# A change to a kernel

A Trainium2 kernel in raw Bass. Each change is traced through the code before it is run; then its result is given, and at the end why.

## The inputs

From the reference program:

~~~python
kernel_name = 'mk_xattn_ffn_d4_seqx_r4_33b433'
~~~

The reference program's inputs, by name, type and shape:

~~~text
x: float32 [2, 1024, 256]
ctx_1024: float32 [2, 77, 256]
mask_BxS2_bk0: bool [2, 77]
mask_BxS2_bf0: bool [2, 77]
mask_BxSxS2_bk0: bool [2, 1024, 77]
L0_xattn_ln_x_w: float32 [256]
L0_xattn_ln_x_b: float32 [256]
L0_xattn_ln_l_w: float32 [256]
L0_xattn_ln_l_b: float32 [256]
L0_xattn_Wq: float32 [256, 512]
L0_xattn_Wkv: float32 [256, 1024]
L0_xattn_q_scale: float32 [64]
L0_xattn_k_scale: float32 [64]
L0_xattn_Wo: float32 [512, 256]
L0_xattn_ln_o_w: float32 [256]
L0_xattn_ln_o_b: float32 [256]
L0_ffn_Wg: float32 [256, 8]
L0_ffn_W1: float32 [8, 256, 512]
L0_ffn_W2: float32 [8, 512, 256]
L1_xattn_Wq: float32 [256, 256]
L1_xattn_bq: float32 [256]
L1_xattn_Wk: float32 [256, 256]
L1_xattn_bk: float32 [256]
L1_xattn_Wv: float32 [256, 256]
L1_xattn_bv: float32 [256]
L1_xattn_Wo: float32 [256, 256]
L1_xattn_bo: float32 [256]
L1_ffn_ln1_g: float32 [256]
L1_ffn_ln1_b: float32 [256]
L1_ffn_w_qkv: float32 [256, 768]
L1_ffn_b_qkv: float32 [768]
L1_ffn_w_o: float32 [256, 256]
L1_ffn_b_o: float32 [256]
L1_ffn_ln2_g: float32 [256]
L1_ffn_ln2_b: float32 [256]
L1_ffn_gate_w: float32 [256, 8]
L1_ffn_gate_b: float32 [8]
L1_ffn_W1: float32 [8, 256, 1024]
L1_ffn_b1: float32 [8, 1024]
L1_ffn_W2: float32 [8, 1024, 256]
L1_ffn_b2: float32 [8, 256]
L2_xattn_Wq: float32 [256, 256]
L2_xattn_Wkv: float32 [512, 256]
L2_xattn_Wo: float32 [256, 256]
L2_xattn_nbias: float32 [1]
L2_ffn_gate_w: float32 [8, 256]
L2_ffn_gate_b: float32 [8]
L2_ffn_w1: float32 [8, 256, 1024]
L2_ffn_b1: float32 [8, 1024]
L2_ffn_w2: float32 [8, 1024, 256]
L2_ffn_b2: float32 [8, 256]
L3_xattn_Wq: float32 [256, 256]
L3_xattn_Wkv: float32 [512, 256]
L3_ffn_w_gate: float32 [704, 256]
L3_ffn_w_up: float32 [704, 256]
L3_ffn_w_down: float32 [256, 704]
~~~

## The kernel

This version passes the check below. Parts that the changes do not touch are left out, as marked.

~~~python
from contextlib import ExitStack
import numpy as np
import concourse.bass as bass
from concourse import mybir
ALU = mybir.AluOpType
ACT = mybir.ActivationFunctionType
AX = mybir.AxisListType
F32 = mybir.dt.float32
F32R = mybir.dt.float32r
BF16 = mybir.dt.bfloat16
I32 = mybir.dt.int32
U32 = mybir.dt.uint32
U8 = mybir.dt.uint8
P = 128
B, S, D = 2, 1024, 256
T = B * S
NT = T // P
BT = S // P
DC = D // P
KV = 77
# ... lines 21 to 38 left out
        done = self.stack.__exit__(*exc)
        Stage.retired = Stage.retired + self.semaphores
        return done
    def sb(self, name, shape, dt=F32):
        return self.stack.enter_context(self.nc.sbuf_tensor(f"{self.name}_{name}", shape, dt))
# ... lines 44 to 119 left out
def layer_norm(nc, core, name, rows_out=None, second_eps=None, gain=None, shift=None,
               source=None):
# ... lines 122 to 228 left out
def cross_attention(nc, core, name, wq, wk, wv, transposed, wo=None, bq=None, bk=None, bv=None, bo=None,
                    key_mask=None, pair_mask=None, nbias=None):
    soft = pair_mask is None
    SC = HD16 ** -0.5
    PARTS = B * DC
    QUAD = 4
    SIDE = P // QUAD
    QUADS = 2 * PARTS
    STEPS = 2 * QUADS
# ... lines 238 to 240 left out
    with Stage(nc, name) as st:
# ... lines 242 to 250 left out
        qT = st.sb("qT", [P, PARTS, S])
        probs = st.sb("probs", [KV, 2, QUAD, 512])
        sums = st.sb("sums", [P, 2, 2, 512])
# ... lines 254 to 257 left out
        if soft:
            q16 = st.sb("q16", [P, PARTS, S], BF16)
            k16 = st.sb("k16", [P, PARTS, 2, KV], BF16)
            one_row = st.sb("one_row", [P, 2])
            minus_max = st.sb("minus_max", [P, NT, BLOCK])
            q_half = st.sb("q_half", [P, 2, S])
        else:
            positive = st.sb("positive", [KV, 2, 2, 512])
            barred = st.sb("barred", [P, NT, KV])
            barredT = st.sb("barredT", [KV, B, S], BF16)
# ... lines 268 to 321 left out
        def _(pool):
# ... lines 323 to 331 left out
            for n in range(2 * PARTS):
                m, g = n // DC, n % DC
                part, x = DC * (m * 512 // S) + g, m * 512 % S
                pool.wait_ge(q_copied, n + 1)
                pool.tensor_copy(q16[:, part, x:x + 512], qT[:, part, x:x + 512]).then_inc(narrowed, 1)
        @block.tensor
        def _(pe):
# ... lines 339 to 359 left out
            def queries(m):
                for g in range(DC):
# ... lines 362 to 364 left out
                    elif n < 4:
# ... lines 366 to 372 left out
            def peak(job):
# ... lines 374 to 378 left out
                for g in range(DC):
                    for r in (2 * two, 2 * two + 1):
                        rows = slice(SIDE * r, SIDE * (r + 1))
                        done = pe.matmul(banks[:, 4 + r, 2 * g * KV:2 * (g + 1) * KV],
                                         q16[rows, DC * b + g, s * P:(s + 1) * P],
                                         k16[rows, DC * b + g, :, :], start=True, stop=(key_mask is None),
                                         tile_position=(SIDE * r, 0))
                        if key_mask is not None:
                            done = pe.matmul(banks[:, 4 + r, 2 * g * KV:2 * (g + 1) * KV], ones16[rows, :],
                                             mask_rows[rows, b, 0:2, :], start=False, stop=True,
                                             tile_position=(SIDE * r, 0))
# ... lines 390 to 420 left out
            def score(t):
# ... lines 422 to 425 left out
                for two in range(2):
                    if t:
                        pe.wait_ge(probs_done if soft else score_read, 2 * (t - 1) + two + 1)
                    for r in (2 * two, 2 * two + 1):
                        rows = slice(SIDE * r, SIDE * (r + 1))
                        now = q_half[rows, quad % 2, x:x + 512] if soft else qT[rows, part, x:x + 512]
                        done = pe.matmul(banks[0:KV, r, :], k_half[rows, odd, part, :], now, start=True, stop=soft,
                                         tile_position=(SIDE * r, 0))
# ... lines 434 to 441 left out
            def value(t):
# ... lines 443 to 446 left out
                for r, n in enumerate(heads_of(quad)):
                    done = pe.matmul(sums_ps[r * SIDE:(r + 1) * SIDE, t % 2, :], v_wide[:, n, :],
                                     probs[:, t % 2, r, :], start=True, stop=True, tile_position=(0, r * SIDE))
# ... lines 450 to 462 left out
            for t in range(STEPS):
# ... lines 464 to 466 left out
                if t % 2 == 0 and t + 2 < STEPS and soft:
# ... lines 468 to 470 left out
            value(STEPS - 1)
# ... lines 472 to 494 left out
        def _(act):
# ... lines 496 to 506 left out
            for n in range(2 * PARTS):
                m, g = n // DC, n % DC
                part, x = DC * (m * 512 // S) + g, m * 512 % S
# ... lines 510 to 521 left out
            for t in range(STEPS):
# ... lines 523 to 541 left out
            copy(STEPS - 1)
# ... lines 543 to 550 left out
        def _(dve):
# ... lines 552 to 557 left out
            after(dve.tensor_reduce(parity[:], core.head_mask[:].rearrange("p (r x) -> p x r", x=2), AX.X, ALU.add))
            if soft:
                after(dve.tensor_reduce(one_row[:], core.ident[:].rearrange("p (r x c) -> p c x r", x=2, c=HD16)[:, 0, :, :],
                                        AX.X, ALU.add))
# ... lines 562 to 575 left out
            for x in range(2):
                if soft:
                    after(dve.tensor_scalar(k16[:, :, x, :], kT[:], parity[:, x:x + 1], None, ALU.mult))
# ... lines 579 to 596 left out
            if soft:
                dve.wait_ge(cleared, 5 if key_mask is not None else 3)
                for job in range(JOBS):
# ... lines 600 to 602 left out
                    dve.tensor_reduce(goal[:, 2 * two:2 * two + 2, :],
                                      banks[:, 4 + 2 * two:6 + 2 * two, 0:QUAD * KV].rearrange(
                                          "p r (n k) -> p r n k", k=KV), AX.X, ALU.max,
# ... lines 606 to 637 left out
            for t in range(STEPS):
                if t % 2 == 0 and t + 2 < STEPS and soft:
# ... lines 640 to 666 left out
def gate(nc, core, name, routing, w, transposed, bias, kind, probs_out=None):
    SIDE = P // 4
    with Stage(nc, name) as st:
# ... lines 670 to 690 left out
        def chain(eng, sem, at=0):
            count = [at]
# ... lines 693 to 712 left out
        def _(pe):
# ... lines 714 to 720 left out
            for c in range(DC):
                for q in range(4):
                    done = pe.matmul(logitsT_ps[q * SIDE:(q + 1) * SIDE, :], w_sb[:, c, :],
                                     core.xT[:, c, q * 512:(q + 1) * 512], start=(c == 0), stop=(c == DC - 1),
                                     tile_position=(0, q * SIDE))
# ... lines 726 to 741 left out
        def _(dve):
# ... lines 743 to 755 left out
            if kind != "pair_softmax":
                after(dve.tensor_reduce(pick[:], score[:], AX.X, ALU.max))
# ... lines 758 to 760 left out
                after(dve.tensor_reduce(pick[:], work[:], AX.X, ALU.add))
# ... lines 762 to 766 left out
            for k in range(2):
                top_k = top[:, k, :].unsqueeze(2).to_broadcast(wide)
                after(dve.tensor_reduce(top[:, k, :], score[:], AX.X, ALU.max))
                after(dve.tensor_tensor(work[:], score[:], top_k, ALU.is_equal))
                after(dve.tensor_tensor(work[:], work[:], offset[:], ALU.mult))
                after(dve.tensor_reduce(pick[:], work[:], AX.X, ALU.min))
# ... lines 773 to 783 left out
def choose_for_experts(nc, core, name, probs, chosen):
    CAP = T // E
    BITS = 30
    with Stage(nc, name) as st:
# ... lines 788 to 833 left out
        def _(dve):
            STEPS = 4
# ... lines 836 to 841 left out
            with dve.Fori(0, BITS) as k:
                now = bit[:, bass.ds(k, 1)].to_broadcast([P, E])
                dve.tensor_tensor(candidate[:], least[:], now, ALU.bitwise_or).then_inc(step, 1)
                dve.wait_ge(step, STEPS * k + 1)
                dve.tensor_tensor(reached[:], probs[:], candidate[:].bitcast(F32).unsqueeze(1).to_broadcast([P, NT, E]),
                                  ALU.is_ge).then_inc(step, 1)
                dve.wait_ge(step, STEPS * k + 2)
                dve.tensor_reduce(of_partition[:], reached[:].rearrange("p t e -> p e t"), AX.X,
                                  ALU.add).then_inc(summed, 1)
                dve.wait_ge(counted, k + 1)
                dve.scalar_tensor_tensor(out=enough[:], in0=count_ps[:, 0:E], scalar=float(CAP), in1=now,
                                         op0=ALU.is_ge, op1=ALU.mult).then_inc(step, 1)
                dve.wait_ge(step, STEPS * k + 3)
                dve.tensor_tensor(least[:], least[:], enough[:], ALU.bitwise_or).then_inc(step, 1)
                dve.wait_ge(step, STEPS * k + 4)
            dve.sem_inc(least_ready, 1)
            dve.wait_ge(least_turned, 1)
            dve.tensor_copy(smallest_sb[:], least_ps[:, 0:1]).then_inc(step, 1)
            n = STEPS * BITS + 1
            dve.wait_ge(step, n)
            smallest = smallest_sb[:, 0:1]
            dve.tensor_scalar(rank[:], probsT[:], smallest, None, ALU.is_gt, ALU.add,
                              accum_out=count[:]).then_inc(step, 1)
            dve.tensor_scalar(hit[:], probsT[:], smallest, None, ALU.is_equal).then_inc(step, 1)
            dve.wait_ge(step, n + 2)
            dve.tensor_scalar(rest[:], count[:], -1.0, float(CAP), ALU.mult, ALU.add).then_inc(step, 1)
            dve.tensor_tensor_scan(rank[:], hit[:], zeros[:], 0.0, ALU.add, ALU.add).then_inc(step, 1)
            dve.wait_ge(step, n + 4)
            dve.scalar_tensor_tensor(out=hit[:], in0=rank[:], scalar=rest[:, 0:1], in1=hit[:], op0=ALU.is_le,
                                     op1=ALU.mult).then_inc(step, 1)
            dve.wait_ge(step, n + 5)
            dve.scalar_tensor_tensor(out=hit[:], in0=probsT[:], scalar=smallest, in1=hit[:], op0=ALU.is_gt,
                                     op1=ALU.add).then_inc(found, 1)
            dve.wait_ge(back_done, 1)
            dve.tensor_copy(chosen[:], back).then_inc(chosen_done, 1)
            dve.wait_ge(chosen_done, 1)
def pick_expert(nc, name, probs, chosen, routing):
    wide = [P, NT, E]
    with Stage(nc, name) as st:
        score = st.sb("score", wide)
        offset = st.sb("offset", wide)
        work = st.sb("work", wide)
        top = routing.top[:, 0, :]
        free = st.sb("free", [P, NT])
        offset_done, step = st.sem("offset_done"), st.sem("step")
        block = st.block()
        @block.gpsimd
        def _(pool):
            pool.iota(offset[:], pattern=[[0, NT], [1, E]], base=-E, channel_multiplier=0,
                      allow_small_or_imprecise_dtypes=True).then_inc(offset_done, 1)
        @block.vector
        def _(dve):
            n = 0
            def after(ins):
                nonlocal n
                ins.then_inc(step, 1)
                n += 1
                dve.wait_ge(step, n)
            def over_experts(x):
                return x[:].unsqueeze(2).to_broadcast(wide)
            after(dve.tensor_reduce(free[:], chosen[:], AX.X, ALU.max))
            after(dve.tensor_scalar(free[:], free[:], -1.0, 1.0, ALU.mult, ALU.add))
            after(dve.tensor_tensor(chosen[:], chosen[:], over_experts(free), ALU.add))
            after(dve.tensor_scalar(work[:], chosen[:], 2.0, -2.0, ALU.mult, ALU.add))
            after(dve.tensor_tensor(score[:], probs[:], work[:], ALU.add))
            after(dve.tensor_reduce(top, score[:], AX.X, ALU.max))
            after(dve.tensor_tensor(work[:], score[:], top.unsqueeze(2).to_broadcast(wide), ALU.is_equal))
            dve.wait_ge(offset_done, 1)
            after(dve.tensor_tensor(work[:], work[:], offset[:], ALU.mult))
            after(dve.tensor_reduce(free[:], work[:], AX.X, ALU.min))
            after(dve.tensor_tensor(routing.hot[:, 0, :, :], offset[:], over_experts(free), ALU.is_equal))
class HeadSpec:
    def __init__(self, heads, width, keys, scale, dtype, peak_rows, peak_row, split, q_units):
        self.heads, self.width, self.keys, self.scale, self.dtype = heads, width, keys, scale, dtype
        self.peak_rows, self.peak_row, self.split = peak_rows, peak_row, split
        self.n = B * heads
        self.chunks = -(-keys // P)
        self.q_units = q_units
        self.unit = S // q_units
        self.units = self.chunks * q_units
    def chunk_rows(self, c):
        return min(P, self.keys - c * P)
def pair_attention(nc, core, name, spec, qT, kT, q16, k16, mask_bias, values):
    HW, KEYS, CHUNKS, SC = spec.width, spec.keys, spec.chunks, spec.scale
    WC = spec.heads // 2
    PAIRS = B * WC
# ... lines 928 to 949 stand in the diff
    for t in range(STEPS + 4):
# ... lines 951 to 959 stand in the diff
    for t in range(-1, STEPS + 4):
        for item in work_at[t]:
            number[item] = count
            reader = "scalar" if item[0] == WEIGH else "vector"
            seen[reader] += 1
            reads.append((reader, seen[reader]))
            count += 1
# ... lines 967 to 973 stand in the diff
        probs = st.sb("probs", [P, SLOTS_OF_PROBS, 2, 512])
        by_vector, by_pool = (core.xT[:, x, :].rearrange("p (v r s) -> p v r s", v=2, r=2) for x in range(2))
        weights = st.sb("weights", [P, 512])
        compact = st.sb("compact", [P, 2, 2, 4])
        inverse = st.sb("inverse", [P, 2, 2, 4])
        spread = st.sb("spread", [P, 2, 512])
        weights_dram = nc.dram_tensor(f"{name}_inverse_rows", [2, 2, 512], F32, kind="Internal").ap()
        score_ps = st.ps("score_ps", [P, 2, 2, 512])
        sums_ps = st.ps("sums_ps", [P, 512])
        shared_ps = st.ps("shared_ps", [P, BANKS, 512])
        high_ones = st.sem("high_ones")
        prepared, ones_done = st.sem("prepared"), st.sem("ones_done")
        shared_done, shared_read, weights_copied = st.sem("shared_done"), st.sem("shared_read"), st.sem("weights_copied")
        minus_ready, high_done, max_ready = st.sem("minus_ready"), st.sem("high_done"), st.sem("max_ready")
        max_loaded = [st.sem(f"max_loaded{u}") for u in range(2)]
        score_done, exp_done, value_done = st.sem("score_done"), st.sem("exp_done"), st.sem("value_done")
        vector_added, pool_added = st.sem("vector_added"), st.sem("pool_added")
        sums_copied, compact_loaded = st.sem("sums_copied"), st.sem("compact_loaded")
        inverted, stored = st.sem("inverted"), st.sem("stored")
        spread_loaded = [st.sem(f"spread_loaded{u}") for u in range(2)]
        scaled = st.sem("scaled")
        block = st.block()
        def queries(t):
            g, half, _ = parts(t)
            b, c = place(g)
            return c, slice(b * S + half * 512, b * S + (half + 1) * 512)
        @block.sync
        def _(sp):
            def load_max(g):
                sp.wait_ge(max_ready, g + 1)
                for r in range(2):
                    for part in range(2):
                        row = HW * r + part
                        sp.dma_start(max_rows[row:row + 1, g % 2, :].bitcast(F32),
                                     max_parts[r * BT:(r + 1) * BT, part, :].bitcast(F32)).then_inc(max_loaded[g % 2], 16)
            def invert(w):
                v = w % 2
                sp.wait_ge(weights_copied, w + 1)
                for r in range(2):
                    sp.dma_start(compact[:, v, r, :], weights[HW * r:HW * r + 1, :]).then_inc(compact_loaded, 16)
                sp.wait_ge(inverted, w + 1)
                if w >= 2:
                    sp.wait_ge(spread_loaded[v], 32 * (w // 2))
                sp.dma_start(weights_dram[v, :, :].rearrange("r (p j) -> p r j", j=4), inverse[:, v, :, :]).then_inc(stored, 16)
                sp.wait_ge(stored, 16 * (w + 1))
                if w >= 2:
                    sp.wait_ge(scaled, w - 1)
                for r in range(2):
                    sp.dma_start(spread[HW * r:HW * (r + 1), v, :],
                                 weights_dram[v, r:r + 1, :].to_broadcast([HW, 512])).then_inc(spread_loaded[v], 16)
            sp.wait_ge(prepared, 2)
            for t in range(-1, STEPS + 4):
                for item in work_at[t]:
                    if item[0] == TURN:
                        load_max(item[1])
                    elif item[0] == WEIGH:
                        invert(item[1])
        @block.gpsimd
        def _(pool):
            pool.memset(ones[:], 1.0).then_inc(ones_done, 1)
            def add(t):
                g, half, c = parts(t)
                w = HALVES * g + half
                i = BY_POOL.index(c)
                pool.wait_ge(exp_done, t + 1)
                total = by_pool[:, w % 2, :, :]
                if i == 1:
                    if w >= 2:
                        pool.wait_ge(vector_added, VECTOR_ADDS * (w - 1))
                    first = probs[:, (t - c + BY_POOL[0]) % SLOTS_OF_PROBS, :, :]
                else:
                    pool.wait_ge(pool_added, POOL_ADDS * w + i - 1)
                    first = total
                pool.tensor_tensor(total, first, probs[:, t % SLOTS_OF_PROBS, :, :], ALU.add).then_inc(pool_added, 1)
            def scale(w):
                v = w % 2
                c, to = queries(w * CHUNKS)
                pool.wait_ge(spread_loaded[v], 32 * (w // 2 + 1))
                pool.wait_ge(sums_copied, w + 1)
                pool.tensor_tensor(qT[:, c, to], qT[:, c, to], spread[:, v, :], ALU.mult).then_inc(scaled, 1)
            for t in range(STEPS):
                g, half, c = parts(t)
                if c in BY_POOL[1:]:
                    add(t)
                if c == 7 and t >= CHUNKS:
                    scale(t // CHUNKS - 1)
            scale(HALVES * PAIRS - 1)
            pool.wait_ge(scaled, HALVES * PAIRS)
        @block.tensor
        def _(pe):
            def free(used):
                if used >= BANKS:
                    reader, n = reads[used - BANKS]
                    pe.wait_ge(weights_copied if reader == "scalar" else shared_read, n)
            def share(item):
                used = number[item]
                bank = shared_ps[:, used % BANKS, :]
                free(used)
# ... lines 1072 to 1080 stand in the diff
                    pe.transpose(bank[0:2 * BT, 0:P], minus_max[:], core.ident[:]).then_inc(shared_done, 1)
                else:
                    w = item[1]
                    pe.wait_ge(vector_added, VECTOR_ADDS * (w + 1))
                    for r in range(2):
                        done = pe.matmul(bank[HW * r:HW * (r + 1), :], ones[:, 0:HW], by_vector[:, w % 2, r, :],
                                         start=True, stop=True, tile_position=(0, HW * r))
                    done.then_inc(shared_done, 1)
            def score(t):
                g, half, chunk = parts(t)
                b, c = place(g)
                rows = spec.chunk_rows(chunk)
                if t % PER == 0:
                    pe.wait_ge(max_loaded[g % 2], 64 * (g // 2 + 1))
                if t >= 2:
                    pe.wait_ge(exp_done, t - 1)
                for r in range(2):
                    of = slice(HW * r, HW * (r + 1))
                    pe.matmul(score_ps[0:rows, t % 2, r, :], ones2[of, 0:rows], max_rows[of, g % 2, half * 512:(half + 1) * 512],
                              start=True, stop=False, tile_position=(HW * r, 0))
                for r in range(2):
                    of = slice(HW * r, HW * (r + 1))
                    done = pe.matmul(score_ps[0:rows, t % 2, r, :], kT[of, c, b, chunk * P:chunk * P + rows],
                                     qT[of, c, queries(t)[1]], start=False, stop=True, tile_position=(HW * r, 0))
                done.then_inc(score_done, 1)
            def value(t):
                g, half, chunk = parts(t)
                b, c = place(g)
                rows = spec.chunk_rows(chunk)
                pe.wait_ge(exp_done, t + 1)
                if chunk == 0 and t:
                    pe.wait_ge(sums_copied, t // CHUNKS)
                for r in range(2):
                    done = pe.matmul(sums_ps[HW * r:HW * (r + 1), :], values[0:rows, b * spec.heads + 2 * c + r, chunk, :],
                                     probs[0:rows, t % SLOTS_OF_PROBS, r, :], start=(chunk == 0), stop=(chunk == CHUNKS - 1),
                                     tile_position=(0, HW * r))
                done.then_inc(value_done, 1)
            pe.wait_ge(ones_done, 1)
            pe.wait_ge(prepared, 2)
            for item in work_at[-1]:
                share(item)
            for t in range(STEPS):
                score(t)
                for item in work_at[t]:
                    share(item)
                if t:
                    value(t - 1)
            value(STEPS - 1)
            for t in range(STEPS, STEPS + 4):
                for item in work_at[t]:
                    share(item)
        @block.scalar
        def _(act):
            def copy(w):
                act.wait_ge(value_done, CHUNKS * (w + 1))
                c, to = queries(w * CHUNKS)
                act.activation(qT[:, c, to], sums_ps[:], ACT.Copy).then_inc(sums_copied, 1)
            def take(item):
                w, used = item[1], number[item]
                act.wait_ge(shared_done, used + 1)
                if w:
                    act.wait_ge(compact_loaded, 32 * w)
                act.activation(weights[:], shared_ps[:, used % BANKS, :], ACT.Copy).then_inc(weights_copied, 1)
            act.wait_ge(prepared, 2)
            for t in range(STEPS + 4):
                if t < STEPS:
                    g, half, chunk = parts(t)
                    rows = spec.chunk_rows(chunk)
                    act.wait_ge(score_done, t + 1)
                    if t >= SLOTS_OF_PROBS:
                        past = t - SLOTS_OF_PROBS
                        w, c = past // CHUNKS, past % CHUNKS
                        act.wait_ge(value_done, past + 1)
                        if c in BY_POOL:
                            act.wait_ge(pool_added, POOL_ADDS * w + max(BY_POOL.index(c), 1))
                        else:
                            act.wait_ge(vector_added, VECTOR_ADDS * w + max(BY_VECTOR.index(c), 1))
                    if chunk == CHUNKS - 1:
                        act.activation(probs[0:rows, t % SLOTS_OF_PROBS, :, :], score_ps[0:rows, t % 2, :, :], ACT.Exp,
                                       scale=SC, bias=mask_bias[0:rows, place(g)[0]:place(g)[0] + 1]).then_inc(exp_done, 1)
                    else:
                        act.activation(probs[:, t % SLOTS_OF_PROBS, :, :], score_ps[:, t % 2, :, :], ACT.Exp,
                                       scale=SC).then_inc(exp_done, 1)
                if t % CHUNKS == 0 and t:
                    copy(t // CHUNKS - 1)
                for item in work_at[t]:
                    if item[0] == WEIGH:
                        take(item)
        @block.vector
        def _(dve):
            def take(item):
                used = number[item]
                bank = shared_ps[:, used % BANKS, :]
                n = reads[used][1]
                if item[0] == PEAK:
                    _, g, s, x, r = item
# ... lines 1177 to 1184 stand in the diff
                        dve.tensor_reduce(minus_max[:], part_max[:, g % 2, :, :, :].rearrange("p r s x -> p (r s) x"),
                                          AX.X, ALU.max, negate=True).then_inc(minus_ready, 1)
                else:
                    g = item[1]
                    rows = bank[0:2 * BT, 0:P]
                    dve.wait_ge(shared_done, used + 1)
                    if g:
                        dve.wait_ge(max_loaded[(g - 1) % 2], 64 * ((g - 1) // 2 + 1))
                    if g >= 2:
                        dve.wait_ge(score_done, PER * (g - 1))
                    dve.tensor_copy(max_parts[:, 0, :], rows).then_inc(high_done, 1)
                    dve.wait_ge(high_done, g + 1)
                    dve.tensor_tensor(max_parts[:, 1, :], rows, max_parts[:, 0, :].bitcast(F32),
                                      ALU.subtract).then_inc(shared_read, 1)
                    dve.wait_ge(shared_read, n)
                    dve.sem_inc(max_ready, 1)
            def add(t):
                g, half, c = parts(t)
                w = HALVES * g + half
                i = BY_VECTOR.index(c)
                rows = spec.chunk_rows(c)
                dve.wait_ge(exp_done, t + 1)
                total = by_vector[0:rows, w % 2, :, :]
                if i == 1:
                    if w >= 2:
                        dve.wait_ge(shared_done, number[WEIGH, w - 2] + 1)
                    first = probs[0:rows, (t - c + BY_VECTOR[0]) % SLOTS_OF_PROBS, :, :]
                else:
                    dve.wait_ge(vector_added, VECTOR_ADDS * w + i - 1)
                    first = total
                dve.tensor_tensor(total, first, probs[0:rows, t % SLOTS_OF_PROBS, :, :], ALU.add).then_inc(vector_added, 1)
            def merge(w):
                dve.wait_ge(pool_added, POOL_ADDS * (w + 1))
                dve.wait_ge(vector_added, VECTOR_ADDS * w + VECTOR_ADDS - 1)
                total = by_vector[:, w % 2, :, :]
                dve.tensor_tensor(total, total, by_pool[:, w % 2, :, :], ALU.add).then_inc(vector_added, 1)
            def invert(w):
                dve.wait_ge(compact_loaded, 32 * (w + 1))
                if w >= 2:
                    dve.wait_ge(stored, 16 * (w - 1))
                dve.reciprocal(inverse[:, w % 2, :, :], compact[:, w % 2, :, :]).then_inc(inverted, 1)
            dve.memset(max_rows[:].bitcast(F32), 0.0).then_inc(prepared, 1)
            dve.memset(ones2[:].bitcast(F32), 0.0).then_inc(high_ones, 1)
            dve.wait_ge(high_ones, 1)
            for r in range(2):
                dve.memset(ones2[HW * r:HW * r + 2, :].bitcast(F32), 1.0).then_inc(high_ones, 1)
            dve.wait_ge(high_ones, 3)
            dve.sem_inc(prepared, 1)
            for item in work_at[-1]:
                take(item)
            for t in range(STEPS + 4):
                for item in work_at[t]:
                    if item[0] != WEIGH:
                        take(item)
                if 1 <= t <= STEPS and (t - 1) % CHUNKS in BY_VECTOR[1:]:
                    add(t - 1)
                w = t // CHUNKS - 1
                if t % CHUNKS == 2 and 0 <= w:
                    merge(w)
                if t % CHUNKS == 6 and 0 <= w and t < STEPS:
                    invert(w)
            invert(HALVES * PAIRS - 1)
QUAD = 4
def quad_attention(nc, core, name, q_dram, k_dram, values, q_narrow, k_narrow, out):
    W1 = HD16 + 1
    SIDE = P // QUAD
    SC = HD16 ** -0.5
    HALVES = S // 512
    PER = HALVES * BT
    GROUPS = B * H16 // QUAD
    STEPS = GROUPS * PER
    RING, SLOTS_OF_PROBS = 3, 3
    HL = 4 * HD16
    PEAKS = BT * HALVES * 2
    AHEAD = PEAKS + 8
    PEAK, TURN, FOLD = "peak", "turn", "fold"
    def place(g):
        b, c, x = g // 4, g // 2 % 2, g % 2
        return b, c, x
    def heads_of(g):
        b, c, x = place(g)
        return [b * H16 + GH * c + 2 * r + x for r in range(QUAD)]
    work_at = {t: [] for t in range(-1, STEPS + 1)}
    for m in range(GROUPS * PEAKS):
        g, s, x, pair = m // PEAKS, m % PEAKS // 4, m % 4 // 2, m % 2
        work_at[-1 if m < AHEAD else (m - AHEAD) // 2].append((PEAK, g, s, x, pair))
    for g in range(GROUPS):
        work_at[PER * (g - 1) + PER - (AHEAD - PEAKS) // 2 if g else -1].append((TURN, g))
        work_at[min(PER * (g + 1) + 2, STEPS)].append((FOLD, g))
    number, count = {}, 0
    for t in range(-1, STEPS + 1):
        for item in work_at[t]:
            number[item] = count
            count += 1
    with Stage(nc, name) as st:
        q = st.sb("q", [HL + 2, 2, QUAD, S], F32R)
        k = st.sb("k", [HL + 2, 2, QUAD, S], F32R)
        part_max = st.sb("part_max", [P, 2, QUAD, BT, HALVES])
# ... lines 1283 to 1285 left out
        sums = st.sb("sums", [P, HALVES, 512])
# ... lines 1287 to 1293 left out
        shared_done, shared_read = st.sem("shared_done"), st.sem("shared_read")
# ... lines 1295 to 1300 left out
        def _(sp):
            def load(g):
                u = g % 2
                n = heads_of(g)
                if g >= 2:
                    sp.wait_ge(score_done, QUAD * PER * (g - 1))
# ... lines 1307 to 1325 left out
        def _(pe):
            def share(item):
                used = number[item]
                two = shared_ps[:, used % 2, :, :]
                if used >= 2:
                    pe.wait_ge(shared_read, used - 1)
                if item[0] == PEAK:
                    _, g, s, x, pair = item
                    b, c, odd = place(g)
                    for i in range(2):
                        r = 2 * pair + i
                        rows = slice(32 * r, 32 * (r + 1))
                        at = b * S + s * P
                        done = pe.matmul(two[:, i, :], q_narrow[rows, c, at:at + P],
                                         k_narrow[rows, odd, c, b * S + x * 512:b * S + (x + 1) * 512],
                                         start=True, stop=True, tile_position=(32 * r, 0))
                elif item[0] == TURN:
# ... lines 1343 to 1349 left out
                done.then_inc(shared_done, 1)
            def score(t, r):
                g, half, c = t // PER, t % PER // BT, t % BT
                u = g % 2
                if t % PER == 0 and r == 0:
# ... lines 1355 to 1361 left out
            def value(t):
                g, c = t // PER, t % BT
# ... lines 1364 to 1366 left out
                for r, n in enumerate(heads_of(g)):
                    done = pe.matmul(sums_ps[r * SIDE:(r + 1) * SIDE, :], values[:, n, c, :],
                                     probs[:, t % SLOTS_OF_PROBS, r, :], start=(c == 0), stop=(c == BT - 1),
                                     tile_position=(0, r * SIDE))
                done.then_inc(value_done, 1)
            pe.wait_ge(ones_done, 1)
            for item in work_at[-1]:
                share(item)
            for t in range(STEPS):
                items = work_at[t]
# ... lines 1377 to 1384 left out
            value(STEPS - 1)
            for item in work_at[STEPS]:
                share(item)
        @block.scalar
        def _(act):
            def copy(part):
                act.wait_ge(value_done, BT * (part + 1))
                if part >= HALVES:
                    act.wait_ge(shared_done, number[FOLD, part // HALVES - 1] + 1)
                act.activation(sums[:, part % HALVES, :], sums_ps[:], ACT.Copy).then_inc(sums_copied, 1)
            for t in range(STEPS):
# ... lines 1396 to 1404 left out
            copy(STEPS // BT - 1)
        @block.vector
        def _(dve):
            def take(item):
                used = number[item]
                two = shared_ps[:, used % 2, :, :]
                dve.wait_ge(shared_done, used + 1)
                if item[0] == PEAK:
# ... lines 1413 to 1415 left out
                    dve.tensor_reduce(part_max[:, g % 2, 2 * pair:2 * pair + 2, s, x], two, AX.X,
                                      ALU.max).then_inc(shared_read, 1)
                    if (s, x, pair) == (BT - 1, HALVES - 1, 1):
                        dve.wait_ge(shared_read, used + 1)
                        dve.tensor_reduce(minus_max[:], part_max[:, g % 2, :, :, :].rearrange("p r s x -> p (r s) x"), AX.X,
                                          ALU.max, negate=True).then_inc(minus_ready, 1)
                elif item[0] == TURN:
# ... lines 1423 to 1428 left out
                    dve.tensor_tensor(max_rows[:, 1, :], rows, max_rows[:, 0, :].bitcast(F32),
                                      ALU.subtract).then_inc(shared_read, 1)
                    dve.wait_ge(shared_read, used + 1)
                    dve.sem_inc(max_ready, 1)
                else:
# ... lines 1434 to 1436 left out
                    if g:
                        dve.wait_ge(shared_read, number[FOLD, g - 1] + 1)
# ... lines 1439 to 1442 left out
                    dve.tensor_tensor(rows[:, :, :, odd, :], turned[:, :, :, 0:HD16],
                                      rsum[:].unsqueeze(3).to_broadcast([P, BT, QUAD, HD16]),
                                      ALU.mult).then_inc(shared_read, 1)
            dve.memset(k[HL:HL + 2, :, :, :].bitcast(F32), 1.0).then_inc(ones_done, 1)
            for t in range(-1, STEPS + 1):
                for item in work_at[t]:
                    take(item)
            dve.wait_ge(shared_read, count)
def output_normed(nc, core, name, outT, wo, gain, shift, chunks):
    GROUP = 4
    GROUPS = NT // GROUP
    with Stage(nc, name) as st:
# ... lines 1455 to 1457 left out
        rows = st.sb("rows", [P, NT, D])
# ... lines 1459 to 1489 left out
        def _(act):
            act.wait_ge(eps_done, 1)
            def roots(g):
                of = slice(g * GROUP, (g + 1) * GROUP)
# ... lines 1494 to 1502 left out
        def _(dve):
# ... lines 1504 to 1512 left out
            def apply(g):
                of = slice(g * GROUP, (g + 1) * GROUP)
# ... lines 1515 to 1533 left out
def output_rows(nc, core, name, spec, heads_out, wo, bo, target, norm=None, whole_rows=None):
# ... lines 1535 to 1546 left out
        rows = st.sb("rows", [P, NT if norm is not None else 1, D])
# ... lines 1548 to 1641 left out
def project_split(nc, core, name, w_qkv, b_qkv, q_dram, k_dram, values, q_narrow, k_narrow):
    QB = T // 512
    with Stage(nc, name) as st:
# ... lines 1645 to 1720 left out
        def _(dve):
            dve.tensor_reduce(parity[:], core.head_mask[:].rearrange("p (r x) -> p x r", x=2), AX.X,
# ... lines 1723 to 1742 left out
def project_normed(nc, core, name, spec, ctx, ln_w, ln_b, wq, wkv, q_scale, k_scale, mask, qT, kT, q16, k16,
                   mask_bias, values):
    HN, HW = spec.heads, spec.width
    W = HN * HW
    WC = W // P
    KEYS = spec.keys
    with Stage(nc, name) as st:
# ... lines 1750 to 1780 left out
        jobs += [(1, b, S, KV) for b in range(B)]
        v_jobs = [(t // BT, t % BT * P, P) for t in range(NT)] + [(b, S, KV) for b in range(B)]
        NJ = len(jobs)
        def source(b, x, rows):
            return [ctxT[:, c, b, :] if x == S else core.xT[:, c, b * S + x:b * S + x + rows] for c in range(DC)]
        @block.sync
        def _(sp):
# ... lines 1788 to 1792 left out
            for r in range(P // HW):
                sp.dma_start(scale_col[r * HW:(r + 1) * HW, 0:1], q_scale.rearrange("(p o) -> p o", o=1)).then_inc(loaded, 16)
                sp.dma_start(scale_col[r * HW:(r + 1) * HW, 1:2], k_scale.rearrange("(p o) -> p o", o=1)).then_inc(loaded, 16)
# ... lines 1796 to 1799 left out
        def _(pool):
            for i, (kind, b, x, rows) in enumerate(jobs[0:2 * NT]):
                pool.wait_ge(copied, i + 1)
                if kind:
                    pool.tensor_copy(k16[:, :, b, x:x + rows], kT[:, :, b, x:x + rows]).then_inc(narrowed, 1)
                else:
                    pool.tensor_copy(q16[:, :, b * S + x:b * S + x + rows], qT[:, :, b * S + x:b * S + x + rows]).then_inc(narrowed, 1)
            pool.wait_ge(narrowed, 2 * NT)
        n_loaded = 16 * (6 + B + 2 * (P // HW))
        @block.tensor
        def _(pe):
# ... lines 1811 to 1826 left out
            for i, (kind, b, x, rows) in enumerate(jobs):
                if x == S:
# ... lines 1829 to 1848 left out
        def _(act):
# ... lines 1850 to 1859 left out
            def copy(i):
                kind, b, x, rows = jobs[i]
                act.wait_ge(turned, i + 1)
                dst = kT[:, :, b, x:x + rows] if kind else qT[:, :, b * S + x:b * S + x + rows]
# ... lines 1864 to 1878 left out
        def _(dve):
# ... lines 1880 to 1904 left out
            def scale(i):
# ... lines 1906 to 1914 left out
                dve.tensor_tensor(unit[0:rows, i % 2, :].rearrange("p (h w) -> p h w", w=HW),
                                  row_ps[0:rows, i % 4, 0:W].rearrange("p (h w) -> p h w", w=HW),
                                  length[0:rows, i % 4, :].unsqueeze(2).to_broadcast([rows, HN, HW]),
                                  ALU.mult).then_inc(unit_done, 1)
            for i, (kind, b, x, rows) in enumerate(jobs):
                dve.wait_ge(squared, i + 1)
                dve.tensor_reduce(length[0:rows, i % 4, :], square[0:rows, i % 2, :].rearrange(
                    "p (h w) -> p h w", w=HW), AX.X, ALU.add).then_inc(summed, 1)
# ... lines 1923 to 1925 left out
            for i, (b, x, rows) in enumerate(v_jobs):
                dve.wait_ge(v_done, i + 1)
                dve.tensor_copy(values[0:rows, b * HN:(b + 1) * HN, x // P, 0:HW],
                                v_ps[0:rows, i % 2, 0:W].rearrange("p (h w) -> p h w", w=HW)).then_inc(v_copied, 1)
# ... lines 1930 to 1932 left out
            for b in range(B):
                if b:
                    dve.wait_ge(substituted, 3 * b)
                dve.tensor_tensor(filled[:], kT[:, :, b, S:KEYS], valid[:, b, :].unsqueeze(1).to_broadcast([P, WC, KV]),
# ... lines 1937 to 1940 left out
                dve.tensor_tensor(k16[:, :, b, S:KEYS], filled[:], from_first[:], ALU.add).then_inc(substituted, 1)
# ... lines 1942 to 1951 left out
def fp4_scale(dve, after, src, s, rows):
    after(dve.tensor_reduce(s.peak[0:rows, :], fp4_blocks(src), AX.X, ALU.max, apply_absolute_value=True))
# ... lines 1954 to 1975 left out
def fp4_weights(nc, core, name, rows_in, w_gate, w_up, w_down, gateT, upT, downT, I):
# ... lines 1977 to 1979 left out
    with Stage(nc, name) as st:
# ... lines 1981 to 1990 left out
        def _(pool):
# ... lines 1992 to 1998 left out
            for t in range(0, NT, TILES):
                part = slice(t * D, (t + TILES) * D)
# ... lines 2001 to 2071 left out
def fp4_ffn(nc, core, name, gateT, upT, downT, I):
    IC = -(-I // P)
    HI = I // 2
    with Stage(nc, name) as st:
# ... lines 2076 to 2148 left out
        def _(pe):
# ... lines 2150 to 2163 left out
            def body(t, u, i):
                pe.wait_ge(x_placed[u], 16 * (i + 1))
                at_least(pe, h_done, t)
                for w, bank in ((gateT, gate_ps), (upT, up_ps)):
                    for a in range(2):
                        for c in range(DC):
                            done = pe.matmul(bank[:, a, 0:HI], xqT[:, u, c, :], w[:, c, a * HI:(a + 1) * HI],
# ... lines 2171 to 2198 left out
        self.sb = stage.sb("w2", [P, E, F // P, D])
# ... lines 2200 to 2207 left out
def sparse_experts(nc, core, name, routing, rows, F, w1, second, b1, b2, func, affine=None):
# ... lines 2209 to 2217 left out
    with Stage(nc, name) as st:
# ... lines 2219 to 2249 left out
        columns = st.sb("columns", [P, 2, DC])
        w1_sb = st.sb("w1", [P, WB, DC, F])
        row_sb = st.sb("row", [P, WB, D])
# ... lines 2253 to 2458 left out
        def _(dve):
# ... lines 2460 to 2490 left out
            for k in range(K):
                after(dve.tensor_tensor(work[:], place[:], routing.hot[:, k, :, :], ALU.mult))
                after(dve.tensor_reduce(position[:, k, :], work[:], AX.X, ALU.add))
# ... lines 2494 to 2500 left out
            for k in range(K):
                part = slice(k * NT, (k + 1) * NT)
# ... lines 2503 to 2512 left out
            after(dve.tensor_reduce(slot_expert[:], slot_number[:], AX.X, ALU.add))
# ... lines 2514 to 2552 left out
def build(nc, a, out, stages=STAGES):
    Stage.retired = []
    with Stage(nc, "core") as top, nc.allow_non_contiguous_dma(reason="vectors of one number a partition"):
        core = Core(nc, top)
        load_inputs(nc, core, a["x"], a["ctx_1024"])
        if "L0_xattn" in stages:
            layer_norm(nc, core, "ln0x", second_eps=LN_EPS, gain=a["L0_xattn_ln_l_w"], shift=a["L0_xattn_ln_l_b"])
            spec = HeadSpec(8, 64, S + KV, 8.0, F32, 65, 65, False, 2)
            with Stage(nc, "self0") as att:
                WC = spec.heads * spec.width // P
                values = att.sb("values", [P, spec.n, spec.chunks, spec.width])
                qT, kT = att.sb("qT", [P, WC, T]), att.sb("kT", [P, WC, B, spec.keys])
                q16, k16 = att.sb("q16", [P, WC, T], BF16), att.sb("k16", [P, WC, B, spec.keys], BF16)
                mask_bias = att.sb("mask_bias", [KV, B])
                project_normed(nc, core, "qkv0", spec, a["ctx_1024"], a["L0_xattn_ln_x_w"], a["L0_xattn_ln_x_b"],
                               a["L0_xattn_Wq"], a["L0_xattn_Wkv"], a["L0_xattn_q_scale"], a["L0_xattn_k_scale"],
                               a["mask_BxS2_bk0"], qT, kT, q16, k16, mask_bias, values)
                pair_attention(nc, core, "heads0", spec, qT, kT, q16, k16, mask_bias, values)
# ... lines 2571 to 2573 left out
                rows = moe.sb("rows", [P, NT, D])
# ... lines 2575 to 2590 left out
        if "L1_ffn" in stages:
            with Stage(nc, "l1f") as keep:
                rows = keep.sb("rows", [P, NT, D])
                layer_norm(nc, core, "ln1f", rows_out=rows, second_eps=LN_EPS, gain=a["L1_ffn_ln1_g"],
                           shift=a["L1_ffn_ln1_b"])
                spec = HeadSpec(H16, HD16, S, HD16 ** -0.5, F32R, 4 * HD16, 4 * HD16, True, 2)
                with Stage(nc, "self1") as att:
# ... lines 2598 to 2600 left out
                    q_dram = nc.dram_tensor("l1_queries", [2, spec.n, HD16, S], F32, kind="Internal").ap()
                    k_dram = nc.dram_tensor("l1_keys", [2, spec.n, HD16, S], F32, kind="Internal").ap()
# ... lines 2603 to 2626 left out
                rows = moe.sb("rows", [P, NT, D])
# ... lines 2628 to 2642 left out
                rows = ffn.sb("rows", [P, NT, D])
# ... lines 2644 to 2650 left out
def kernel(**inputs):
# ... lines 2652 to 2660 left out
    out = nc.dram_tensor("out", (B, S, D), F32, kind="ExternalOutput").ap()
# ... lines 2662 to 2664 left out
~~~

## The check

Each version is built for the chip and then run in the instruction-level simulator with its race detector on. The run must end, and the outputs must be finite and agree with the reference within bounds. A version can fail by a data race, a semaphore race, a deadlock, NaN or inf, wrong values, a read of memory that it has not written, or a refusal by the build. The simulator fills memory that was never written with NaN and refuses most reads of bytes that still belong to an earlier tile. The race detector takes semaphore waits and drains, with what follows from them, as order. Queue order serves between TensorE's matmuls and transposes, except in the row-tile case below; on another engine it does not order a compute instruction's write after an earlier compute instruction's read, whatever the distance. It also counts as data races, when nothing orders them, two engines on one PSUM bank and 32-partition quadrant, reads included; two matmuls from different row tiles of one tiling mode into one bank and quadrant; and two Pool instructions in which different Q7 cores both read or both write the same 16 partitions, the cores being counted from each operand's start partition. A wait on an engine's compute instruction covers its earlier compute instructions. Most reads of SBUF or PSUM bytes last written under another tensor's name are refused, padding included.

## Change 1, to the kernel above

~~~diff
--- before.py
+++ after.py
@@ -928,22 +928,26 @@
     HALVES = S // 512
     PER = HALVES * CHUNKS
     STEPS = PAIRS * PER
-    THIRDS = 3
-    PIECE = KEYS // THIRDS
-    UNITS = BT * THIRDS * 2
+    TOKENS = S // 512
+    CONTEXTS = [(0, 3), (3, 6), (6, 8)]
+    UNITS = BT * TOKENS * 2 + len(CONTEXTS)
+    BOTH = 2
     SLOTS_OF_PROBS, BANKS = 5, 3
     LAST = KEYS - (CHUNKS - 1) * P
     BY_POOL = [1, 3, 5, 6, 7]
     BY_VECTOR = [0, 2, 4, CHUNKS - 1]
     POOL_ADDS, VECTOR_ADDS = len(BY_POOL) - 1, len(BY_VECTOR)
-    NO_UNITS, TURN_AT, WEIGH_AT = (3, 12), 15, {3: 1, 12: 0}
-    LEAD = 9
+    TURN_AT, WEIGH_AT = 15, {3: 1, 12: 0}
+    LEAD = 3 * 2
     PEAK, TURN, WEIGH = "peak", "turn", "weigh"
     def place(g):
         return g // WC, g % WC
     def parts(t):
         return t // PER, t % PER // CHUNKS, t % CHUNKS
-    units = [(PEAK, g, s, x, r) for g in range(PAIRS) for s in range(BT) for x in range(THIRDS) for r in range(2)]
+    units = []
+    for g in range(PAIRS):
+        units += [(PEAK, g, s, x, r) for s in range(BT) for x in range(TOKENS) for r in range(2)]
+        units += [(PEAK, g, i, TOKENS, BOTH) for i in range(len(CONTEXTS))]
     work_at = {t: [] for t in range(-1, STEPS + 4)}
     work_at[-1] = units[0:UNITS] + [(TURN, 0)] + units[UNITS:UNITS + LEAD]
     left = units[UNITS + LEAD:]
@@ -951,9 +955,12 @@
         g, s = t // PER, t % PER
         if s in WEIGH_AT and 0 <= HALVES * g + WEIGH_AT[s] - (s == 3) * HALVES < HALVES * PAIRS:
             work_at[t].append((WEIGH, HALVES * g + WEIGH_AT[s] - (s == 3) * HALVES))
-        if s not in NO_UNITS and t < STEPS:
-            work_at[t] += left[0:3]
-            left = left[3:]
+        if t < STEPS and s != PER - 1:
+            work_at[t] += left[0:2]
+            left = left[2:]
+        elif t < STEPS:
+            work_at[t] += left[0:1]
+            left = left[1:]
         if s == TURN_AT and g + 1 < PAIRS:
             work_at[t].append((TURN, g + 1))
     number, reads, count, seen = {}, [], 0, {"vector": 0, "scalar": 0}
@@ -967,7 +974,7 @@
     with Stage(nc, name) as st:
         ones = st.sb("ones", [P, P])
         ones2 = st.sb("ones2", [P, P], F32R)
-        part_max = st.sb("part_max", [P, 2, 2, BT, THIRDS])
+        part_max = st.sb("part_max", [P, 2, 2, BT, TOKENS + 1])
         minus_max = st.sb("minus_max", [P, 2 * BT])
         max_parts = st.sb("max_parts", [2 * BT, 2, P], F32R)
         max_rows = st.sb("max_rows", [P, 2, S], F32R)
@@ -1072,9 +1079,18 @@
                 if item[0] == PEAK:
                     _, g, s, x, r = item
                     b, c = place(g)
+                    if r == BOTH:
+                        for i in range(*CONTEXTS[s]):
+                            for r in range(2):
+                                rows = slice(HW * r, HW * (r + 1))
+                                at, to = b * S + i * P, (2 * (i - CONTEXTS[s][0]) + r) * KV
+                                done = pe.matmul(bank[:, to:to + KV], q16[rows, c, at:at + P], k16[rows, c, b, S:KEYS],
+                                                 start=True, stop=True, tile_position=(HW * r, 0))
+                        done.then_inc(shared_done, 1)
+                        return
                     rows = slice(HW * r, HW * (r + 1))
                     at = b * S + s * P
-                    pe.matmul(bank[:, 0:PIECE], q16[rows, c, at:at + P], k16[rows, c, b, x * PIECE:(x + 1) * PIECE],
+                    pe.matmul(bank, q16[rows, c, at:at + P], k16[rows, c, b, x * 512:(x + 1) * 512],
                               start=True, stop=True, tile_position=(HW * r, 0)).then_inc(shared_done, 1)
                 elif item[0] == TURN:
                     pe.wait_ge(minus_ready, item[1] + 1)
@@ -1177,8 +1193,14 @@
                     dve.wait_ge(shared_done, used + 1)
                     if g >= 2 and (s, x, r) == (0, 0, 0):
                         dve.wait_ge(minus_ready, g - 1)
-                    dve.tensor_reduce(part_max[:, g % 2, r, s, x:x + 1], bank[:, 0:PIECE], AX.X, ALU.max).then_inc(shared_read, 1)
-                    if (s, x, r) == (BT - 1, THIRDS - 1, 1):
+                    if r == BOTH:
+                        i, j = CONTEXTS[s]
+                        dve.tensor_reduce(part_max[:, g % 2, :, i:j, x].rearrange("p r s -> p s r"),
+                                          bank[:, 0:2 * (j - i) * KV].rearrange("p (s r k) -> p s r k", r=2, k=KV), AX.X,
+                                          ALU.max).then_inc(shared_read, 1)
+                    else:
+                        dve.tensor_reduce(part_max[:, g % 2, r, s, x:x + 1], bank, AX.X, ALU.max).then_inc(shared_read, 1)
+                    if (s, x, r) == (len(CONTEXTS) - 1, TOKENS, BOTH):
                         dve.wait_ge(shared_read, n)
                         if g:
                             dve.wait_ge(shared_done, number[TURN, g - 1] + 1)
~~~

### Trace

1. The hunks, in order.
- Constants: `THIRDS`, `PIECE` and `NO_UNITS` go. New are `TOKENS`, `CONTEXTS`, `BOTH`, a new `UNITS` and `LEAD = 6`. `units` gains three context units per pair `g`.
- Schedule: two units per step, one at `s == PER - 1`.
- `part_max` last dimension becomes `TOKENS + 1`.
- TensorE `share`: a `BOTH` branch writes several matmuls into one `shared_ps` bank and makes one `shared_done` increment. Token units now fill the whole `bank`.
- VectorE `take`: a `BOTH` reduce into `part_max[:, g % 2, :, i:j, x]`, and a new trigger for the `minus_max` reduce.

2. Numbers. `HeadSpec(8, 64, S + KV, ...)` gives HW = 64, KEYS = 1101, CHUNKS = 9, WC = 4, PAIRS = 8. HALVES = 2, PER = 18, STEPS = 144, BT = 8, TOKENS = 2. UNITS = 8·2·2 + 3 = 35, in all 280 units. `part_max` keeps the shape [P, 2, 2, 8, 3], since TOKENS + 1 = 3 = old THIRDS. No SBUF or PSUM allocation grows.

3. Schedule. Is every unit placed, and do a pair's units come before its TURN? `work_at[-1]` takes units 0 to 34, TURN 0, then units 35 to 40. `left` holds 239 units. One period consumes 17·2 + 1 = 35. At period 0, steps s = 0 to 15 consume 32 units, indices 41 to 72. Pair 1 ends at index 69, after 29 units of `left`, which is the first unit of step 14. TURN 1 is appended at step 15, after it. Since a period consumes exactly UNITS, the offset repeats: in period g, pair g + 1 ends at step 14. In period 6, 239 − 210 = 29 units remain at its start, so pair 7 ends at t = 108 + 14 = 122 and TURN 7 stands at t = 123. All units are placed, and later slices of `left` are empty.

4. Can the units of pair g + 2 that precede TURN g + 1 block? In period 0, units 70, 71, 72 belong to pair 2. Unit 70 is (2, 0, 0, 0), at step 14. On VectorE it waits `dve.wait_ge(minus_ready, g - 1)` = 1, met by pair 0's `minus_max` reduce. It writes `part_max[:, 0, ...]`, last read by that reduce, so the wait orders the write after the read. Pair 1's trigger is unit 69, (s, x, r) = (2, 2, 2) = `(len(CONTEXTS) - 1, TOKENS, BOTH)`. It waits `shared_read >= n`, its own reduce, and `shared_done >= number[TURN, 0] + 1`, already issued. It raises `minus_ready` to 2, which `pe.wait_ge(minus_ready, item[1] + 1)` needs at TURN 1. No cycle forms here.

5. WEIGH steps now also carry units (s = 3, 12). WEIGH comes first in `work_at[t]`. On TensorE at t = 12 it waits `vector_added >= 4`, reached by `merge(0)` at VectorE step 11. The two units after it are taken by VectorE at step 12, after that merge. TensorE's `free(used)` for a bank three items after WEIGH waits `weights_copied`, which ScalarE raises in `take` at its step 12. That needs `exp_done` work up to `score(12)`, issued before the shares of step 12, and `value_done >= 8`, from `value(7)` issued at step 8. The chain runs forward only.

6. Semaphore counts. Each item still makes exactly one `shared_done` increment: the `BOTH` branch increments on the last `done` and returns. The Trainium skill, TensorE page, states that matmuls complete in program order, so one increment on the last covers the group. Each vector item makes one `shared_read` increment in either branch, so `reads` and `number` stay true.

7. Token units. `pe.matmul(bank, q16[rows, c, at:at + P], k16[rows, c, b, x * 512:(x + 1) * 512], ...)` writes [128, 512] fp32, one 2 KiB bank, the limit for a matmul. Keys 0 to 1023 are covered by x = 0, 1. `shared_ps` is [P, 3, 512], and each item gets bank `used % 3`. Consecutive units r = 0 and r = 1 are different row tiles but go to different banks. A bank is reused three items later, then by the other row tile, but `free(used)` waits on the reader of item used − 3, and that reader waited on `shared_done`. The two writes are therefore semaphore-ordered.

8. Context units, values. For CONTEXTS[0] = (0, 3), `to` = 0, 77, 154, 231, 308, 385, ending at 462 ≤ 512. For (6, 8) it ends at 308. `k16[rows, c, b, S:KEYS]` is 77 wide and is written under that name in `project_normed` by `dve.tensor_tensor(k16[:, :, b, S:KEYS], ...)`; the old third piece, keys 734 to 1100, read it too. Every matmul has `start=True, stop=True`, so clearing written-bits loses no partial sum. The read `"p (s r k) -> p s r k"` matches `to = (2·s + r)·KV`, and reads only written columns. The output view is [P, j − i, 2], matching. The three ranges cover s = 0 to 7 at x = 2, so all of `part_max[:, g % 2]` is written before the `minus_max` reduce. The inner `for r in range(2)` rebinds `r`, harmless before the `return`.

9. Context units, bank use. Do two row tiles write one bank without order? Take unit 32, item (PEAK, 0, 0, 2, 2), `used` = 32, bank 32 % 3 = 2. First matmul: i = 0, r = 0, `tile_position=(0, 0)`, rows 0 to 63, output `bank[:, 0:77]`. The stationary operand has 128 columns, so the output spans all 128 partitions, all four quadrants. Second matmul: r = 1, `tile_position=(64, 0)`, rows 64 to 127, output `bank[:, 77:154]`, same bank, same four quadrants. Both contract 64 rows with 128 columns, one tiling mode, different row tiles. Between them stands no wait: the only waits are `free(used)` before the loop, and the only increment is after it. The Trainium skill, PSUM page, states that different row tiles cannot access one bank at the same time, that software must synchronise them, and that a different address in the same bank and quadrant still collides. The check excludes queue order across row tiles and counts this pair as a data race. The disjoint columns do not help.

10. Weighing. Steps 3 to 8 close: counts, coverage and waits hold. Step 9 is structural and present on every schedule, first at unit 32 in `work_at[-1]`, before any `score`. All new operands are legal in shape and memory; the printed lines show no ground for a refusal at build. The forecast is a PSUM bank conflict between the r = 0 and r = 1 matmuls of the `BOTH` branch, reported as a data race.

Verdict before the run: it fails with a data race (chance of passing: 4 in 100).

### Result

The version failed with a data race.

~~~text
PsumBankConflict: PSUM bank conflict (core 0): PE WRITE(heads0_shared_ps) and the earlier PE WRITE(heads0_shared_ps) both use PSUM bank 7, partitions 0-31, and nothing orders them: the earlier instruction is PE instruction #313 and engine PE is only synchronized with PE instructions through #310. PSUM collision: two Tensor Engine matmuls from different row tiles (stationary operands at SBUF partitions 0 and 64, tiling mode 64x128) write the same PSUM bank quadrant (partitions 0-127 and 0-127) without ordering. The PE array runs different row tiles of one tiling mode concurrently; on trn2 this is NRT error 1004 (PSUM_COLLISION) at 4 or more fp32 columns per matmul and silently wrong sums at 1-2 columns.
Prior Instruction I-1980 :  PE Matmult wait:S[heads0_shared_read]>=30 out=[dt.float32@heads0_shared_ps_set+1024:[[1536, 128], [1, 77]]] in=[dt.bfloat16@self0_k16_set+1024:[[8808, 64], [1, 77]], dt.bfloat16@self0_q16_set:[[8192, 64], [1, 128]]] start_tensor_calc=True stop_tensor_calc=True tile_size=(64, 128) tile_position=(0, 0) 
Current Instruction I-1981 :  PE Matmult out=[dt.float32@heads0_shared_ps_set+1101:[[1536, 128], [1, 77]]] in=[dt.bfloat16@self0_k16_set+564736:[[8808, 64], [1, 77]], dt.bfloat16@self0_q16_set+524288:[[8192, 64], [1, 128]]] start_tensor_calc=True stop_tensor_calc=True tile_size=(64, 128) tile_position=(64, 0) 
~~~

## Trying a fix

Step 9 found it: I-1980 and I-1981 are unit 32's first two `BOTH` matmuls, row tiles 0 and 64, at columns 0 and 77 of PSUM bank 7. In this patch one bank serves one row tile per item. Splitting by `r` lets `free(used)` order the tiles without another semaphore.

~~~diff
--- before.py
+++ after.py
@@ -930,7 +930,6 @@
     STEPS = PAIRS * PER
     TOKENS = S // 512
-    CONTEXTS = [(0, 3), (3, 6), (6, 8)]
-    UNITS = BT * TOKENS * 2 + len(CONTEXTS)
-    BOTH = 2
+    CONTEXTS = [(0, 4), (4, 8)]
+    UNITS = (BT * TOKENS + len(CONTEXTS)) * 2
     SLOTS_OF_PROBS, BANKS = 5, 3
     LAST = KEYS - (CHUNKS - 1) * P
@@ -948,5 +947,5 @@
     for g in range(PAIRS):
         units += [(PEAK, g, s, x, r) for s in range(BT) for x in range(TOKENS) for r in range(2)]
-        units += [(PEAK, g, i, TOKENS, BOTH) for i in range(len(CONTEXTS))]
+        units += [(PEAK, g, i, TOKENS, r) for i in range(len(CONTEXTS)) for r in range(2)]
     work_at = {t: [] for t in range(-1, STEPS + 4)}
     work_at[-1] = units[0:UNITS] + [(TURN, 0)] + units[UNITS:UNITS + LEAD]
@@ -956,10 +955,7 @@
         if s in WEIGH_AT and 0 <= HALVES * g + WEIGH_AT[s] - (s == 3) * HALVES < HALVES * PAIRS:
             work_at[t].append((WEIGH, HALVES * g + WEIGH_AT[s] - (s == 3) * HALVES))
-        if t < STEPS and s != PER - 1:
+        if t < STEPS:
             work_at[t] += left[0:2]
             left = left[2:]
-        elif t < STEPS:
-            work_at[t] += left[0:1]
-            left = left[1:]
         if s == TURN_AT and g + 1 < PAIRS:
             work_at[t].append((TURN, g + 1))
@@ -1080,14 +1076,12 @@
                     _, g, s, x, r = item
                     b, c = place(g)
-                    if r == BOTH:
+                    rows = slice(HW * r, HW * (r + 1))
+                    if x == TOKENS:
                         for i in range(*CONTEXTS[s]):
-                            for r in range(2):
-                                rows = slice(HW * r, HW * (r + 1))
-                                at, to = b * S + i * P, (2 * (i - CONTEXTS[s][0]) + r) * KV
-                                done = pe.matmul(bank[:, to:to + KV], q16[rows, c, at:at + P], k16[rows, c, b, S:KEYS],
-                                                 start=True, stop=True, tile_position=(HW * r, 0))
+                            at, to = b * S + i * P, (i - CONTEXTS[s][0]) * KV
+                            done = pe.matmul(bank[:, to:to + KV], q16[rows, c, at:at + P], k16[rows, c, b, S:KEYS],
+                                             start=True, stop=True, tile_position=(HW * r, 0))
                         done.then_inc(shared_done, 1)
                         return
-                    rows = slice(HW * r, HW * (r + 1))
                     at = b * S + s * P
                     pe.matmul(bank, q16[rows, c, at:at + P], k16[rows, c, b, x * 512:(x + 1) * 512],
@@ -1194,12 +1188,12 @@
                     if g >= 2 and (s, x, r) == (0, 0, 0):
                         dve.wait_ge(minus_ready, g - 1)
-                    if r == BOTH:
+                    if x == TOKENS:
                         i, j = CONTEXTS[s]
-                        dve.tensor_reduce(part_max[:, g % 2, :, i:j, x].rearrange("p r s -> p s r"),
-                                          bank[:, 0:2 * (j - i) * KV].rearrange("p (s r k) -> p s r k", r=2, k=KV), AX.X,
+                        dve.tensor_reduce(part_max[:, g % 2, r, i:j, x],
+                                          bank[:, 0:(j - i) * KV].rearrange("p (s k) -> p s k", k=KV), AX.X,
                                           ALU.max).then_inc(shared_read, 1)
                     else:
                         dve.tensor_reduce(part_max[:, g % 2, r, s, x:x + 1], bank, AX.X, ALU.max).then_inc(shared_read, 1)
-                    if (s, x, r) == (len(CONTEXTS) - 1, TOKENS, BOTH):
+                    if (s, x, r) == (len(CONTEXTS) - 1, TOKENS, 1):
                         dve.wait_ge(shared_read, n)
                         if g:
~~~

Each context item now has one row tile and fills 4 · 77 = 308 columns, and `free(used)` orders bank reuse. UNITS becomes 36, matching 18 steps of two. After the initial 42 units, pair 1 still ends at step 14, before TURN 1 at step 15; pair 7 repeats that at t = 122. No allocation or semaphore is added. The remaining risk is a second fault around the busier WEIGH steps, which looks small. Chance of passing: 90 in 100.

The patched version passed the check.

The run confirms that giving each context item one row tile removes the conflict, and that the 36-unit schedule passes; the patched version was not run on a chip. The patch cures the fault. It gives up the joint `BOTH` items, so a pair has four context items instead of three, and the single-unit step at `s == PER - 1`. The regrouping and the schedule passed together; neither was tested alone. One row tile per item is not the only way to order the writes: a joint item with its matmuls grouped by row tile, and a semaphore wait between the two groups, would order them too. That was not tried.

## Why change 1 failed

The rule that decides the case comes from the message and from the Trainium skill, PSUM page: different row tiles must not write one bank and quadrant at the same time, disjoint columns included, and software must synchronise them. Before the change each PEAK item held one `r` and one matmul, so `free(used)` ordered every reuse of a bank by the other row tile.

A chip would be harmed too: 77 columns per matmul is above the limit at which both sources give the collision error (not run on a chip).

The trace in hindsight. The forecast was right, and step 9 decided it. Step 10 saw no ground for a refusal at build, and the build accepted the kernel. The failing run stopped within unit 32, so what steps 3 to 8 say of later steps and of values was not run for that version. The pass of the patched version bears on the parts it kept, not on the 35-unit count or the `BOTH` layout, which it replaced. Step 8 rested in part on left-out `project_normed` lines around the `k16[:, :, b, S:KEYS]` write.

To carry over. When a change packs several matmuls into one PSUM bank to save items, compare their `tile_position` rows. Matmuls from different row tiles of one tiling mode that write the same 32-partition quadrant of one bank need a semaphore wait or an explicit drain between them, even when their columns are disjoint; otherwise they need separate banks or quadrants.
